# A change to a kernel

A Trainium2 kernel in Tile for eight cores. Each change is traced through the code before it is run; then its result is given, and at the end why.

## The inputs

From the reference program:

~~~python
kernel_name = 'mk_macaron_d1_jaxref_r8_f5131b'
~~~

The reference program's inputs, by name, type and shape, before any split over the cores:

~~~text
L0_attn_hidden_states: bfloat16 [4, 512, 256]
L0_attn_w_qkv: bfloat16 [768, 256]
L0_attn_w_o: bfloat16 [256, 256]
L0_ffn_Wg: bfloat16 [256, 8]
L0_ffn_w1: bfloat16 [8, 256, 1024]
L0_ffn_w2: bfloat16 [8, 1024, 256]
~~~

## The kernel

This version passes the check below.

~~~python
import ml_dtypes
import numpy as np
import concourse.bass as bass
import concourse.tile as tile
from concourse import mybir
from concourse.libnrt import (
    CoreAddress,
    get_dma_mask_from_physical,
    logical_to_physical_core_id,
)
F32 = mybir.dt.float32
BF = mybir.dt.bfloat16
ALU = mybir.AluOpType
AF = mybir.ActivationFunctionType
AX = mybir.AxisListType
E = 8
NS = 88
TS = 7 * NS
PIECES = [(q, min(128, TS - q)) for q in range(0, TS, 128)] + [(TS, NS)]
CAP = 640.0
NEG = -30000.0
def input_shard_spec():
    return {"L0_attn_hidden_states": (("core_a", "core_b"), None, None)}
def _tables():
    p = np.arange(128)
    us = (p[:, None] < p[None, :]).astype(np.float32)
    tri = np.where(p[None, :] <= p[:, None], 0.0, NEG)
    j = np.arange(NS)[None, :]
    bf = np.concatenate(
        [
            np.eye(128),
            1024.0 * np.eye(128) - us,
            tri,
            j - p[:, None],
            j - p[:, None] - 128,
            -np.ones((128, 128)),
            np.ones((128, 128)),
        ],
        axis=1,
    )
    core = np.zeros((8, 128, 44), np.float32)
    for c in range(8):
        b, h = c // 2, c % 2
        own = [4 * b + h, 4 * b + 3 - h]
        glob = [4 * (r // 2) + (r % 2 if t == 0 else 3 - r % 2) for r in range(8) for t in range(2)]
        for t in range(2):
            core[c, :, t * 16 : (t + 1) * 16] = [
                float(g < own[t] and not (t == 1 and g == own[0])) for g in glob
            ]
        core[c, :, 32] = h
        core[c, :, 33] = 1 - h
        core[c, :, 34] = 0.0 if h else NEG
        core[c, :, 35] = NEG if h else 0.0
        core[c, :, 36] = -((p % 32) == 16).astype(np.float32)
        core[c, :, 37] = p
        core[c, :, 38] = p + 128
        core[c, :, 39] = 1e-5
    return bf.astype(ml_dtypes.bfloat16), core
def _route(arm, rank):
    dst = logical_to_physical_core_id(arm.logical - arm.logical % 8 + rank, arm.node_id_4)
    a = CoreAddress.from_physical(dst)
    return dict(pid=a.pnc, routing_id=a.rid, dma_engine_mask=get_dma_mask_from_physical(arm.pa.phys, dst))
def kernel(tc: tile.TileContext, ins: dict, outs: list) -> None:
    nc = tc.nc
    x_d = ins["L0_attn_hidden_states"]
    wqkv_d = ins["L0_attn_w_qkv"]
    wo_d = ins["L0_attn_w_o"]
    wg_d = ins["L0_ffn_Wg"]
    w1_d = ins["L0_ffn_w1"]
    w2_d = ins["L0_ffn_w2"]
    out = outs[0]
    tb_np, core_np = _tables()
    tb_d = nc.inline_tensor(tb_np, name="tb")
    core_d = nc.inline_tensor(core_np, name="coretab")
    V, S, P, G = nc.vector, nc.scalar, nc.tensor, nc.gpsimd
    from contextlib import ExitStack
    with ExitStack() as st:
        const = st.enter_context(tc.sbuf_pool(name="const", bufs=1))
        wk = st.enter_context(tc.sbuf_pool(name="wk", bufs=2))
        ps = st.enter_context(tc.psum_pool(name="ps", bufs=1))
        turns = {}
        def bank(ring, shape, dt):
            k = turns[ring] = turns.get(ring, -1) + 1
            return ps.tile(shape, dt, tag=f"A{ring[k % len(ring)]}", bufs=1, name="pA")
        def pA(shape, dt=F32):
            return bank((0, 1, 2, 3, 4, 5), shape, dt)
        pA6 = pA
        def pM(shape, dt=F32):
            return bank((0, 1, 2), shape, dt)
        def pX(shape, dt=F32):
            return bank((3, 4, 5), shape, dt)
        def pC(shape, dt=F32):
            return ps.tile(shape, dt, tag="C", bufs=2, name="pC")
        fin = const.tile([128, 8, 2, 256], BF, name="fin")
        cntR = [const.tile([1, 8, 16], F32, name=f"cntR{i}") for i in range(2)]
        recvT = const.tile([128, 2, 256], BF, name="recvT")
        wB = [const.tile([128, 2048], BF, name=f"wB{e}") for e in range(E)]
        cc = st.enter_context(
            tc.collective(
                replica_groups=[list(range(8))],
                shared_outs=[fin[:], cntR[0][:], cntR[1][:], recvT[:]] + [w[:] for w in wB[2:]],
                sems=13,
            )
        )
        S.preload_act_table_set("natural_log_exp_and_others")
        pid = nc.sync.partition_id()
        h = pid % 2
        xt = const.tile([128, 2, 256], BF, name="xt")
        nc.sync.dma_start(xt[:, 0, :], x_d[0, bass.ds(h * 128, 128), :])
        nc.sync.dma_start(xt[:, 1, :], x_d[0, bass.ds(384 - h * 128, 128), :])
        tb = const.tile([128, tb_np.shape[1]], BF, name="tb")
        nc.scalar.dma_start(tb[:], tb_d[:, :])
        wg = const.tile([128, 2, E], BF, name="wg")
        nc.scalar.dma_start(wg[:], wg_d[:, :].rearrange("(c p) e -> p c e", p=128))
        ct = const.tile([128, 44], F32, name="ct")
        wA = [const.tile([128, 2048], BF, name=f"wA{e}") for e in range(E)]
        w1 = [[w[e][:, 0:1024].rearrange("p (c f) -> p c f", c=2) for w in (wA, wB)] for e in range(E)]
        w2 = [[w[e][:, 1024:2048].rearrange("p (k d) -> p k d", k=4) for w in (wA, wB)] for e in range(E)]
        wqkv = const.tile([128, 6, 256], BF, name="wqkv")
        wo = const.tile([128, 2, 256], BF, name="wo")
        loads = []
        def load(eng, e, own, hh):
            half = hh if own == 0 else 1 - hh
            loads.append(eng.dma_start(w1[e][own], w1_d[e, :, bass.ds(half * 512, 512)].rearrange("(c p) f -> p c f", p=128)))
            loads.append(eng.dma_start(w2[e][own], w2_d[e, bass.ds(half * 512, 512), :].rearrange("(k p) d -> p k d", p=128)))
        load(nc.sync, 0, 0, h)
        load(nc.sync, 0, 1, h)
        load(nc.sync, 1, 0, h)
        nc.sync.dma_start(ct[:], core_d[bass.ds(pid, 1), :, :].rearrange("o p f -> (o p) f"))
        load(nc.sync, 2, 0, h)
        load(nc.sync, 1, 1, h)
        for e in range(3, E):
            load(nc.sync, e, 0, h)
        for k in range(12, len(loads)):
            tc.add_manual_dep(
                loads[k].ins,
                loads[k - 3].ins.name,
                mybir.DependencyInfo(mybir.DependencyClass.Sync, mybir.DependencyReason.DATA),
                reason="leave the queues free for the sends",
            )
        def load_attention(after):
            for d in (
                nc.sync.dma_start(wqkv[:], wqkv_d[:, :].rearrange("(a p) f -> p a f", p=128)),
                nc.sync.dma_start(wo[:], wo_d[:, :].rearrange("(a p) f -> p a f", p=128)),
            ):
                tc.add_manual_dep(
                    d.ins,
                    after.ins.name,
                    mybir.DependencyInfo(mybir.DependencyClass.Sync, mybir.DependencyReason.DATA),
                    reason="behind the expert weights",
                )
        def send_weights(es):
            for arm in tc.SwitchCoreId([mybir.EngineType.Pool], n=128):
                rt = _route(arm, (arm.logical % 8) ^ 1)
                for e in es:
                    cc.remote_dma(wB[e][:], wA[e][:], remote_sem=cc.sems[5 + e], **rt)
                for e in es:
                    cc.wait_inc(cc.sems[5 + e], bin(rt["dma_engine_mask"]).count("1"), acquire=[wB[e][:]])
        ident = tb[:, 0:128]
        A0 = tb[:, 128:256]
        tri = tb[:, 256:384]
        iota = [tb[:, 384 + t * NS : 384 + (t + 1) * NS] for t in range(2)]
        o = 384 + 2 * NS
        nones = tb[:, o : o + 128]
        ones = tb[:, o + 128 : o + 256]
        eps = const.tile([128, 1], F32, name="eps")
        V.memset(eps[:], 1e-5)
        limit = const.tile([1, 1], F32, name="limit")
        V.memset(limit[:], 256.0 - NS)
        onesf = const.tile([1, 128], F32, name="onesf")
        V.memset(onesf[:], 1.0)
        ncs = const.tile([128, E], F32, name="ncs")
        pcs = pC([128, E])
        for c in range(2):
            P.matmul(pcs[:], lhsT=nones, rhs=wg[:, c, :], start=c == 0, stop=c == 1)
        V.tensor_copy(ncs[:], pcs[:])
        wqp = const.tile([128, 2, 4, 128], BF, name="wqp")
        wkp = const.tile([128, 2, 4, 128], BF, name="wkp")
        wvT = const.tile([128, 2, 256], BF, name="wvT")
        woT = const.tile([128, 2, 256], BF, name="woT")
        va = const.tile([128, 4, 16, 17], BF, name="va")
        Mp = const.tile([128, 4, 4, 4, 32], BF, name="Mp")
        rep = [const.tile([128, 2, 8], F32, name=f"rep{i}") for i in range(2)]
        V.memset(wqp[:], 0.0)
        for i in range(2):
            V.memset(rep[i][:], 3.0e38)
        V.memset(wkp[:], 0.0)
        V.memset(va[:, :, :, 16:17], 1.0)
        V.memset(Mp[:], 0.0)
        def order(first, then):
            tc.add_manual_dep(
                then.ins,
                first.ins.name,
                mybir.DependencyInfo(mybir.DependencyClass.NoSync, mybir.DependencyReason.DATA),
                reason="program order",
            )
        def warm(n, first=None):
            if n:
                pw = pA([128, 512])
                for _ in range(n):
                    m = P.matmul(pw[:], lhsT=wqp[:, 0, 0, :], rhs=wqp[:, 0, :, :], start=True, stop=True)
                    if first is not None:
                        order(first, m)
        def stats():
            mv = wk.tile([128, 2, 2], F32, name="mv")
            rs = wk.tile([128, 2], F32, name="rs")
            def one(t, src):
                stt = wk.tile([128, 6], F32, name="stt")
                V.bn_stats(stt[:], src)
                V.bn_aggr(mv[:, t, :], stt[:])
                S.activation(rs[:, t : t + 1], mv[:, t, 1:2], AF.Ln, bias=eps)
                S.activation(rs[:, t : t + 1], rs[:, t : t + 1], AF.Exp, scale=-0.5)
            return mv, rs, one
        def normalise(t, src, dst, mv, rs):
            return V.tensor_scalar(dst[:, t, :], src[:, t, :], mv[:, t, 0:1], rs[:, t : t + 1], ALU.subtract, ALU.mult)
        def transpose_tile(t, src, dst, copy):
            pt = pA([128, 2, 128], BF)
            for c in range(2):
                P.transpose(pt[:, c, :], src[:, t, c * 128 : (c + 1) * 128], ident)
            copy(dst[:, :, t * 128 : (t + 1) * 128], pt[:])
        def moe_start():
            xT = wk.tile([128, 2, 256], BF, name="xT")
            plg = pC([128, 2, E])
            lg = wk.tile([128, 2, E], F32, name="lg")
            mv, rs, one = stats()
            plast = [None]
            def tile_(t, xb, src):
                transpose_tile(t, xb, xT, S.copy)
                for c in range(2):
                    plast[0] = P.matmul(plg[:, t, :], lhsT=xT[:, c, t * 128 : (t + 1) * 128], rhs=wg[:, c, :], start=c == 0, stop=c == 1)
                one(t, src)
                V.scalar_tensor_tensor(lg[:, t, :], ncs[:], mv[:, t, 0:1], plg[:, t, :], ALU.mult, ALU.add)
            return lg, mv, rs, tile_, plast
        def moe(i, xb, x_res, finish, hooks, start):
            T = f"m{i}"
            lg, mv, rs, _, plast = start
            warm(3, plast[0])
            mx = wk.tile([128, 2, 8], F32, name="mx")
            lgr = wk.tile([128, 2, E], F32, name="lgr")
            un = wk.tile([128, 2, E], BF, name="un")
            xn = wk.tile([128, 2, 256], BF, name="xn")
            for t in range(2):
                V.max(mx[:, t, :], lg[:, t, :])
            V.tensor_copy(rep[i][:, :, 0:2], mx[:, :, 0:2])
            for t in range(2):
                V.match_replace(lgr[:, t, :], rep[i][:, t, :], lg[:, t, :], -3.0e38)
            sel = V.tensor_scalar(un[:], lgr[:], -2.9e38, None, ALU.is_gt)
            for t in range(2):
                order(sel, normalise(t, xb, xn, mv, rs))
            pcum = pA([128, 3, 2, E])
            P.matmul(pcum[:, 0, 0, :], lhsT=A0, rhs=un[:, 0, :], start=True, stop=True)
            P.matmul(pcum[:, 0, 1, :], lhsT=A0, rhs=un[:, 1, :], start=True, stop=False)
            P.matmul(pcum[:, 0, 1, :], lhsT=nones, rhs=un[:, 0, :], start=False, stop=True)
            P.matmul(pcum[0:1, 1, :, :], lhsT=nones[:, 0:1], rhs=un[:], start=True, stop=True)
            for t in range(2):
                P.matmul(pcum[0:1, 2, 0, :], lhsT=nones[:, 0:1], rhs=un[:, t, :], start=t == 0, stop=t == 1)
            rk = wk.tile([128, 2, E], BF, name="rk")
            V.tensor_copy(rk[:], pcum[:, 0, :, :])
            warm(2)
            cnt = const.tile([1, 16], F32, name="cnt" + T)
            S.activation(cnt[:], pcum[0:1, 1, :, :].rearrange("p t e -> p (t e)"), AF.Copy, bias=128.0)
            over = const.tile([1, E + 1], F32, name="over" + T)
            S.activation(over[:, 0:E], pcum[0:1, 2, 0, :], AF.Relu, bias=limit[:], accum_out=over[:, E : E + 1])
            flag = nc.values_load(over[:, E : E + 1].bitcast(mybir.dt.int32))
            inc = cc.remote_dma_broadcast_einops(cntR[i][:], cnt[:], remote_sem=cc.sems[i], repeat="R p f -> S p R f")
            cc.wait_inc(cc.sems[i], inc, acquire=[cntR[i][:]])
            Gh = wk.tile([128, 2, E, NS], BF, name="Gh", bufs=1)
            for q in range(2):
                for t in range(2):
                    onehot = V.tensor_tensor(
                        Gh[:, t, q * 4 : q * 4 + 4, :],
                        iota[t].unsqueeze(1).to_broadcast([128, 4, NS]),
                        rk[:, t, q * 4 : q * 4 + 4].unsqueeze(2).to_broadcast([128, 4, NS]),
                        ALU.is_equal,
                    )
            W = V if i == 0 else G
            if "sends" in hooks:
                hooks["sends"]()
            xg = wk.tile([128, 2, E, NS], BF, name="xg", bufs=1)
            for q in range(2):
                for c in range(2):
                    pg = pA([128, 4, NS])
                    for t in range(2):
                        P.matmul(pg[:], lhsT=xn[:, t, c * 128 : (c + 1) * 128], rhs=Gh[:, t, q * 4 : q * 4 + 4, :], start=t == 0, stop=t == 1)
                    if c == 0:
                        S.copy(xg[:, c, q * 4 : q * 4 + 4, :], pg[:])
                    else:
                        V.tensor_copy(xg[:, c, q * 4 : q * 4 + 4, :], pg[:])
            ex = wk.tile([128, 2, E], F32, name="ex")
            sm = wk.tile([128, 2], F32, name="sm")
            W.tensor_tensor(ex[:], lg[:], mx[:, :, 0:1].to_broadcast([128, 2, E]), ALU.subtract)
            for t in range(2):
                S.activation(ex[:, t, :], ex[:, t, :], AF.Exp, scale=rs[:, t : t + 1], accum_out=sm[:, t : t + 1])
            gate = wk.tile([128, 2, E], F32, name="gate")
            lpos = wk.tile([128, 2, E], F32, name="lpos")
            gpos = wk.tile([128, 2, E], F32, name="gpos")
            pr = wk.tile([1, 2, E, 16], F32, name="pr")
            def gates():
                order(onehot, V.reciprocal(sm[:], sm[:]))
                W.tensor_tensor(gate[:], ex[:], sm[:].unsqueeze(2).to_broadcast([128, 2, E]), ALU.mult)
                W.tensor_scalar(gate[:], gate[:], 0.5, None, ALU.mult)
                W.tensor_tensor(lpos[:], rk[:], ct[:, 37:39].unsqueeze(2).to_broadcast([128, 2, E]), ALU.add)
                for t in range(2):
                    W.tensor_tensor(
                        pr[:, t, :, :],
                        cntR[i][:].rearrange("o r (t e) -> o e (r t)", e=E),
                        ct[0:1, t * 16 : (t + 1) * 16].unsqueeze(1).to_broadcast([1, E, 16]),
                        ALU.mult,
                    )
            NP = len(PIECES)
            ysb = [wk.tile([128, 256], BF, name=f"ysb{p}", bufs=1) for p in range(NP)]
            GT = wk.tile([128, 2, NP, 128], BF, name="GT", bufs=1)
            yT = wk.tile([128, 2, TS], BF, name="yT", bufs=1)
            hTs = {}
            last = [None]
            def up(e, hf):
                if hf == 0:
                    hTs[e] = wk.tile([128, 8, NS], BF, name="hT", bufs=3)
                ph = pA([128, 4, NS])
                for f in range(4):
                    for c in range(2):
                        P.matmul(ph[:, f, :], lhsT=w1[e][hf][:, c, f * 128 : f * 128 + 128], rhs=xg[:, c, e, :], start=c == 0, stop=c == 1)
                if hf == 0:
                    last[0] = S.activation(hTs[e][:, 0:4, :], ph[:], AF.Relu)
                else:
                    V.tensor_scalar(hTs[e][:, 4:8, :], ph[:], 0.0, None, ALU.max)
            def down(e):
                py = pA([128, 2, NS])
                for c in range(2):
                    for f in range(8):
                        P.matmul(py[:, c, :], lhsT=w2[e][f // 4][:, f % 4, c * 128 : (c + 1) * 128], rhs=hTs[e][:, f, :], start=f == 0, stop=f == 7)
                S.copy(yT[:, :, e * NS : (e + 1) * NS], py[:])
            def turn(p):
                q, n = PIECES[p]
                py = pA([128, 2, 128], BF)
                for c in range(2):
                    P.transpose(py[0:n, c, :], yT[:, c, q : q + n], ident)
                V.tensor_copy(ysb[p][0:n, :], py[0:n, :, :].rearrange("s c d -> s (c d)"))
            def down_last(e):
                py = pA([NS, 256])
                for f in range(8):
                    P.matmul(py[:], lhsT=hTs[e][:, f, :], rhs=w2[e][f // 4][:, f % 4, :], start=f == 0, stop=f == 7)
                S.copy(ysb[NP - 1][0:NS, :], py[:])
            acc = [None, None]
            Gw = wk.tile([128, 2, E, NS], BF, name="Gw", bufs=1)
            def weights():
                off = wk.tile([1, 16], F32, name="off")
                V.tensor_reduce(off[:], pr[:].rearrange("o t e k -> o (t e) k"), AX.X, ALU.add)
                poff = pA([128, 2, E])
                P.matmul(poff[:].rearrange("p t e -> p (t e)"), lhsT=onesf[:], rhs=off[:], start=True, stop=True)
                V.tensor_tensor(gpos[:], poff[:], lpos[:], ALU.add)
                V.scalar_tensor_tensor(gate[:], gpos[:], CAP, gate[:], ALU.is_lt, ALU.mult)
            def gweights(t, q):
                Q = slice(q * 4, q * 4 + 4)
                W.tensor_tensor(Gw[:, t, Q, :], Gh[:, t, Q, :], gate[:, t, Q].unsqueeze(2).to_broadcast([128, 4, NS]), ALU.mult)
            def gtrans(t, ps_):
                pgt = pA([128, len(ps_), 128], BF)
                G2 = Gw[:, t, :, :].rearrange("p e s -> p (e s)")
                n = 128 if ps_[-1] < NP - 1 else NS
                for j, p in enumerate(ps_):
                    q = PIECES[p][0]
                    P.transpose(pgt[0:n, j, :], G2[:, q : q + n], ident)
                S.copy(GT[0:n, t, ps_[0] : ps_[-1] + 1, :], pgt[0:n, :, :])
            def combine(p):
                n = PIECES[p][1]
                for t in range(2):
                    if acc[t] is None:
                        acc[t] = pC([128, 256])
                    P.matmul(acc[t][:], lhsT=GT[0:n, t, p, :], rhs=ysb[p][0:n, :], start=p == 0, stop=p == NP - 1)
            def overflow():
                with tc.If(flag > 0):
                    xnT = wk.tile([128, 2, 256], BF, name="xnT", bufs=1)
                    for t in range(2):
                        transpose_tile(t, xn, xnT, S.copy)
                    mk = wk.tile([128, 2, E], F32, name="mk", bufs=1)
                    V.tensor_scalar(mk[:], lpos[:], NS - 0.5, None, ALU.is_gt)
                    V.tensor_tensor(mk[:], mk[:], gate[:], ALU.mult)
                    ov = wk.tile([1, E], F32, name="ov", bufs=1)
                    V.scalar_tensor_tensor(ov[:], iota[0][0:1, 0:E], 1.0 / 1024, over[:, 0:E], ALU.mult, ALU.add)
                    om = wk.tile([1, 8], F32, name="om", bufs=1)
                    oi = wk.tile([1, 8], mybir.dt.uint32, name="oi", bufs=1)
                    V.max(om[:], ov[:])
                    V.max_index(oi[:], om[:], ov[:])
                    og = wk.tile([1, E], F32, name="og", bufs=1)
                    oc = wk.tile([1, 1], F32, name="oc", bufs=1)
                    on = wk.tile([1, 1], mybir.dt.int32, name="on", bufs=1)
                    V.tensor_scalar(og[:], over[:, 0:E], 0.5, None, ALU.is_gt)
                    V.tensor_reduce(oc[:], og[:], AX.X, ALU.add)
                    V.tensor_copy(on[:], oc[:])
                    count = nc.values_load(on[:], min_val=0, max_val=E)
                    with tc.For_i(0, count, 1) as k:
                        e = nc.values_load(
                            oi[:, bass.ds(k, 1)].bitcast(mybir.dt.int32),
                            engines=[mybir.EngineType.SP, mybir.EngineType.DVE],
                            min_val=0,
                            max_val=E - 1,
                        )
                        u1 = wk.tile([128, 2, 1024], BF, name="u1", bufs=1)
                        u2 = wk.tile([128, 8, 256], BF, name="u2", bufs=1)
                        nc.sync.dma_start(u1[:], w1_d[bass.ds(e, 1), :, :].rearrange("o (c p) f -> p (o c) f", p=128))
                        nc.sync.dma_start(u2[:], w2_d[bass.ds(e, 1), :, :].rearrange("o (k p) d -> p (o k) d", p=128))
                        me = wk.tile([128, 2], F32, name="me", bufs=1)
                        V.tensor_copy(me[:].unsqueeze(2), mk[:, :, bass.ds(e, 1)])
                        hO = wk.tile([128, 8, 256], BF, name="hO", bufs=1)
                        for q in range(4):
                            ph = pA([128, 2, 256])
                            for f in range(2):
                                for c in range(2):
                                    P.matmul(ph[:, f, :], lhsT=u1[:, c, (q * 2 + f) * 128 : (q * 2 + f + 1) * 128], rhs=xnT[:, c, :], start=c == 0, stop=c == 1)
                            S.activation(hO[:, q * 2 : q * 2 + 2, :], ph[:], AF.Relu)
                        for t in range(2):
                            py = pA([128, 256])
                            for f in range(8):
                                P.matmul(py[:], lhsT=hO[:, f, t * 128 : (t + 1) * 128], rhs=u2[:, f, :], start=f == 0, stop=f == 7)
                            yO = wk.tile([128, 256], BF, name="yO", bufs=1)
                            S.activation(yO[:], py[:], AF.Copy, scale=me[:, t : t + 1])
                            P.matmul(acc[t][:], lhsT=ident, rhs=yO[:], start=False, stop=True, skip_group_check=True)
            late = i == 0
            GW, TA, TB, C0 = (2, 3, 5, 5) if late else (0, 2, 3, 4)
            todo = []
            done = 0
            up(0, 0)
            up(0, 1)
            for e in range(E):
                if e + 1 < E:
                    up(e + 1, 0)
                    if not late:
                        up(e + 1, 1)
                if e == 0:
                    gates()
                if e >= C0:
                    for p in todo:
                        combine(p)
                    todo = []
                while done < NP - 1 and PIECES[done][0] + PIECES[done][1] <= e * NS:
                    turn(done)
                    todo.append(done)
                    done += 1
                if e + 1 < E:
                    down(e)
                else:
                    down_last(e)
                if late and e + 1 < E:
                    up(e + 1, 1)
                if e == GW:
                    weights()
                    gweights(0, 0)
                    if not late:
                        gweights(1, 0)
                        gweights(0, 1)
                        gweights(1, 1)
                elif late and GW < e < GW + 4:
                    gweights(*[None, (1, 0), (0, 1), (1, 1)][e - GW])
                if e == TA:
                    gtrans(0, [0, 1])
                    gtrans(1, [0, 1])
                if e == TB:
                    gtrans(0, [2, 3, 4])
                    gtrans(1, [2, 3, 4])
                    gtrans(0, [5])
                    gtrans(1, [5])
                if e in hooks:
                    hooks[e](last[0])
            for p in todo:
                combine(p)
            combine(NP - 1)
            overflow()
            for t in range(2):
                finish(t, acc[t])
        def attn_weights(js, pA=pA):
            for j in js:
                dst = (wqp, wkp, wvT, woT)[j]
                pt = pA([128, 2, 256], BF)
                for c in range(2):
                    for a in range(2):
                        src = wo[:, a, :] if j == 3 else wqkv[:, j * 2 + a, :]
                        P.transpose(pt[:, c, a * 128 : (a + 1) * 128], src[:, c * 128 : (c + 1) * 128], ident)
                if j < 2:
                    dv = dst[:].rearrange("p c g (r j) -> p (c g r) j", j=32)[:, :, 0:16]
                    sv = pt[:].rearrange("p c (n j) -> p (c n) j", j=16)
                    if j == 0:
                        S.mul(dv, sv, 0.25)
                    else:
                        S.copy(dv, sv)
                else:
                    S.copy(dst[:], pt[:])
        x1 = const.tile([128, 2, 256], F32, name="x1")
        mv1, rs1, one1 = stats()
        def fin1(t, acc):
            V.tensor_tensor(x1[:, t, :], acc[:], xt[:, t, :], ALU.add)
            one1(t, x1[:, t, :])
        with tc.manual_schedule(engines={mybir.EngineType.Pool}):
            start = moe_start()
            for t in range(2):
                start[3](t, xt, xt[:, t, :])
            moe(0, xt, xt, fin1, {"sends": lambda: send_weights(range(2, E)), 5: load_attention}, start)
        xn1 = const.tile([128, 2, 256], BF, name="xn1")
        xn1T = const.tile([128, 2, 256], BF, name="xn1T")
        lo, hi = (0, 1), (2, 3)
        def bias(rs_, pool=None):
            pb = {}
            for r in rs_:
                pb[r] = (pool or pA)([128, 4, 128])
                P.matmul(pb[r][:], lhsT=ident, rhs=tri.unsqueeze(1).to_broadcast([128, 4, 128]), start=True, stop=False, skip_group_check=True)
            return pb
        attn_weights((0, 1))
        pb0 = bias(lo, pC)
        warm(4)
        for t in range(2):
            normalise(t, x1, xn1, mv1, rs1)
            transpose_tile(t, xn1, xn1T, S.copy if t == 0 else V.tensor_copy)
        attn_weights((2, 3))
        for arm in tc.SwitchCoreId([mybir.EngineType.Pool], n=128):
            rt = _route(arm, (arm.logical % 8) ^ 1)
            cc.remote_dma(recvT[:], xn1T[:], remote_sem=cc.sems[2], **rt)
            cc.wait_inc(cc.sems[2], bin(rt["dma_engine_mask"]).count("1"), acquire=[recvT[:]])
        qT = const.tile([128, 4, 256], BF, name="qT")
        kT = const.tile([128, 4, 4, 128], BF, name="kT")
        negone = ct[:, 36:37]
        def kproj(half, gg, pA=pA):
            srcT = xn1T if half == 0 else recvT
            pk = pA([128, 2, 256])
            for g2 in range(2):
                for c in range(2):
                    P.matmul(pk[:, g2, :], lhsT=wkp[:, c, gg * 2 + g2, :], rhs=srcT[:, c, :], start=c == 0, stop=c == 1)
            dk = kT[:, gg * 2 : gg * 2 + 2, half * 2 : half * 2 + 2, :].rearrange("p g t k -> p g (t k)")
            if half == 0:
                V.tensor_scalar(dk, pk[:], negone, None, ALU.add)
            else:
                S.activation(dk, pk[:], AF.Identity, bias=negone)
        def vproj(half, pA=pA):
            srcT = xn1T if half == 0 else recvT
            pv = pA([128, 2, 256])
            for t in range(2):
                for c in range(2):
                    P.matmul(pv[:, t, :], lhsT=srcT[:, c, t * 128 : (t + 1) * 128], rhs=wvT[:, c, :], start=c == 0, stop=c == 1)
            S.copy(va[:, half * 2 : half * 2 + 2, :, 0:16], pv[:].rearrange("p t (n j) -> p t n j", j=16))
        def qproj(gg):
            pq = pA([128, 2, 256])
            for g2 in range(2):
                for c in range(2):
                    P.matmul(pq[:, g2, :], lhsT=wqp[:, c, gg * 2 + g2, :], rhs=xn1T[:, c, :], start=c == 0, stop=c == 1)
            S.copy(qT[:, gg * 2 : gg * 2 + 2, :], pq[:])
        for gg in range(2):
            kproj(0, gg)
            qproj(gg)
        X_, Y_ = slice(0, 128), slice(128, 256)
        mT = const.tile([128, 4, 4], F32, name="mT")
        qV = const.tile([128, 4, 128], BF, name="qV")
        kV = const.tile([128, 4, 128], BF, name="kV")
        vaV = const.tile([128, 16, 17], BF, name="vaV")
        hp = nc.gpsimd.partition_id() % 2
        vK = 3 - hp
        vQ = (1 - hp) * 128
        G.tensor_copy(qV[:], qT[:, :, bass.ds(vQ, 128)])
        def sbank(r, masked, pool=pM):
            if masked:
                return bias((r,), pool)[r]
            return pool([128, 4, 128])
        def run(*jobs, idle=None):
            if idle is not None:
                idle = idle[jobs[0][1] // 2]
            for g in range(4):
                for pb, r, lq, kt_, masked in jobs:
                    R = slice(32 * r, 32 * r + 32)
                    P.matmul(pb[:, g, :], lhsT=lq(R, g), rhs=kt_(R, g), start=not masked, stop=(g == 3) if masked else True, skip_group_check=masked)
                if idle is not None:
                    R = slice(64, 96) if jobs[0][1] < 2 else slice(0, 32)
                    P.matmul(idle.bank[:, 272:400], lhsT=wqp[R, 0, 0, :], rhs=wqp[R, 0, 1, :], start=True, stop=True, skip_group_check=True)
        def top(pb, dst, r):
            V.tensor_reduce(dst(r), pb[:], AX.X, ALU.max)
        def turn_max(n):
            pm = pM([128, 4, 128], BF)
            for g in range(4):
                P.transpose(pm[:, g, :], Mp[:, n, g, :, :].rearrange("p r j -> p (r j)"), ident)
            return pm
        def qaug(n, pm, src):
            dst = const.tile([128, 4, 128], BF, name=f"qa{n}")
            V.tensor_tensor(dst[:], pm[:], src, ALU.add)
            return dst
        def xjob(r, kt_, qa):
            return (pX([128, 4, 128]), r, kt_, lambda R, g: qa[R, g, :], False)
        def expo(job, masked):
            PT = wk.tile([128, 4, 128], BF, name="PT", bufs=12)
            S.activation(PT[:], job[0][:], AF.Exp)
            if masked:
                G.affine_select(PT[:], PT[:], pattern=[[0, 4], [1, 128]], compare_op=ALU.is_ge, fill=0.0, base=0, channel_multiplier=-1)
            return PT
        def pv(o, r, *pts):
            for g in range(4):
                hd = 4 * g + r
                for n, (PT, vr) in enumerate(pts):
                    P.matmul(o.o[:, hd, :], lhsT=PT[:, g, :], rhs=vr(hd), start=n == 0, stop=n == len(pts) - 1)
        class Acc:
            def __init__(self):
                self.bank = pC([128, 512])
                self.o = self.bank[:, 0:272].rearrange("p (n j) -> p n j", j=17)
            def hot(self, n):
                for _ in range(n):
                    P.matmul(self.bank[:, 272:512], lhsT=wqp[:, 0, 0, :], rhs=wqp[:, 0, :, :].rearrange("p g r -> p (g r)")[:, 0:240], start=True, stop=True, skip_group_check=True)
        def kt(n):
            return lambda R, g: kT[R, g, n, :]
        def qt(sl):
            return lambda R, g: qT[R, g, sl]
        def vrow(n):
            return lambda hd: va[:, n, hd, :]
        def mdst(n):
            return lambda r: Mp[:, n, :, r, 16]
        kVf = lambda R, g: kV[R, g, :]
        qVf = lambda R, g: qV[R, g, :]
        mY = lambda r: mT[:, :, r]
        oS = const.tile([128, 2, 16, 17], F32, name="oS")
        oW = const.tile([128, 2, 16, 17], F32, name="oW")
        mX = const.tile([128, 4, 4], F32, name="mX")
        al = const.tile([128, 4, 4, 4], F32, name="al")
        ET = mybir.EngineType
        def scaled(eng, dst, src, n):
            eng.tensor_tensor(dst, src, al[:, n, :, :].rearrange("p g r -> p (g r)").unsqueeze(2).to_broadcast([128, 16, 17]), ALU.mult)
        vV = lambda hd: vaV[:, hd, :]
        with tc.manual_schedule(engines={ET.PE, ET.DVE, ET.Activation, ET.Pool}):
            turns[(0, 1, 2, 3, 4, 5)] = 5
            turns[(0, 1, 2)] = turns[(3, 4, 5)] = 2
            run(*[(pb0[r], r, qt(Y_), kt(1), True) for r in lo])
            b1 = {r: sbank(r, True, pA6) for r in hi}
            run(*[(b1[r], r, qt(Y_), kt(1), True) for r in hi])
            b2 = {r: sbank(r, False, pA6) for r in range(4)}
            for rs_ in (lo, hi):
                run(*[(b2[r], r, qt(Y_), kt(0), False) for r in rs_])
            for r in lo:
                top(pb0[r], mdst(1), r)
            for r in hi:
                top(b1[r], mdst(1), r)
            kproj(1, 0, pC)
            kproj(1, 1, pC)
            G.tensor_copy(kV[:].unsqueeze(2), kT[:, :, bass.ds(vK, 1), :])
            bx = {r: sbank(r, True) for r in lo}
            run(*[(bx[r], r, qt(X_), kt(0), True) for r in lo])
            vproj(0, pC)
            vproj(1, pC)
            for r in range(4):
                top(b2[r], mY, r)
            V.tensor_tensor(Mp[:, 1, :, :, 16], Mp[:, 1, :, :, 16], mT[:], ALU.max)
            pm = turn_max(1)
            bx[2] = sbank(2, True)
            top(bx[0], mdst(0), 0)
            qaY = qaug(1, pm, qT[:, :, Y_])
            top(bx[1], mdst(0), 1)
            yx, yy, xx, vv, pp = {}, {}, {}, {}, {}
            oY, oX = Acc(), Acc()
            j = {r: xjob(r, kt(0), qaY) for r in lo}
            run(*j.values(), idle=(oY, oX))
            for r in lo:
                yx[r] = expo(j[r], False)
            G.tensor_copy(vaV[:].unsqueeze(1), va[:, bass.ds(vK, 1), :, :])
            def step(r, sb, lq, kS, masked, dst, kX, qa, xmask, res):
                jx = xjob(r ^ 1, kX, qa)
                run((sb, r, lq, kS, masked), jx, idle=(oY, oX))
                res[r ^ 1] = expo(jx, xmask)
                return lambda: top(sb, dst, r)
            for r in hi:
                step(r, bx.get(r) or sbank(r, True), qt(X_), kt(0), True, mdst(0), kt(0), qaY, False, yx)()
            t_ = step(0, sbank(0, False), qVf, kVf, False, mdst(2), kt(1), qaY, True, yy)
            pm = turn_max(0)
            t_()
            qaX = qaug(0, pm, qT[:, :, X_])
            step(1, sbank(1, False), qVf, kVf, False, mdst(2), kt(1), qaY, True, yy)()
            step(2, sbank(2, False), qVf, kVf, False, mdst(2), kt(1), qaY, True, yy)()
            pv(oY, 1, (yx[1], vrow(0)), (yy[1], vrow(1)))
            step(3, sbank(3, False), qVf, kVf, False, mdst(2), kt(1), qaY, True, yy)()
            pv(oY, 0, (yx[0], vrow(0)), (yy[0], vrow(1)))
            t_ = step(0, sbank(0, False), qt(Y_), kt(2), False, mY, kt(0), qaX, True, xx)
            pm = turn_max(2)
            t_()
            qaV = qaug(2, pm, qV[:])
            step(1, sbank(1, False), qt(Y_), kt(2), False, mY, kt(0), qaX, True, xx)()
            pv(oY, 3, (yx[3], vrow(0)), (yy[3], vrow(1)))
            step(2, sbank(2, False), qt(Y_), kt(2), False, mY, kt(0), qaX, True, xx)()
            pv(oY, 2, (yx[2], vrow(0)), (yy[2], vrow(1)))
            step(3, sbank(3, False), qt(Y_), kt(2), False, mY, kt(0), qaX, True, xx)()
            V.tensor_tensor(mT[:], mT[:], Mp[:, 1, :, :, 16], ALU.max)
            V.scalar_tensor_tensor(Mp[:, 3, :, :, 16], Mp[:, 2, :, :, 16], ct[:, 35:36], mT[:], ALU.add, ALU.max)
            j = {r: xjob(r, kVf, qaV) for r in lo}
            run(*j.values(), idle=(oY, oX))
            for r in lo:
                vv[r] = expo(j[r], False)
            V.scalar_tensor_tensor(mX[:], Mp[:, 2, :, :, 16], ct[:, 34:35], Mp[:, 0, :, :, 16], ALU.add, ALU.max)
            V.tensor_tensor(al[:, 1, :, :], Mp[:, 1, :, :, 16], Mp[:, 3, :, :, 16], ALU.subtract)
            V.tensor_tensor(al[:, 0, :, :], Mp[:, 0, :, :, 16], mX[:], ALU.subtract)
            V.scalar_tensor_tensor(al[:, 2, :, :], Mp[:, 2, :, :, 16], ct[:, 34:35], mX[:], ALU.add, ALU.subtract)
            V.scalar_tensor_tensor(al[:, 3, :, :], Mp[:, 2, :, :, 16], ct[:, 35:36], Mp[:, 3, :, :, 16], ALU.add, ALU.subtract)
            S.activation(al[:], al[:], AF.Exp)
            pm = turn_max(3)
            qaP = qaug(3, pm, qT[:, :, Y_])
            scaled(V, oS[:, 1, :, :], oY.o, 1)
            pv(oX, 1, (xx[1], vrow(0)))
            pv(oX, 0, (xx[0], vrow(0)))
            j = {r: xjob(r, kVf, qaV) for r in hi}
            run(*j.values(), idle=(oY, oX))
            for r in hi:
                vv[r] = expo(j[r], False)
            pv(oX, 3, (xx[3], vrow(0)))
            pv(oX, 2, (xx[2], vrow(0)))
            scaled(V, oS[:, 0, :, :], oX.o, 0)
            oV = Acc()
            j = {r: xjob(r, kt(2), qaP) for r in lo}
            run(*j.values(), idle=None)
            for r in lo:
                pp[r] = expo(j[r], False)
            for r in range(4):
                pv(oV, r, (vv[r], vV))
            j = {r: xjob(r, kt(2), qaP) for r in hi}
            run(*j.values(), idle=None)
            for r in hi:
                pp[r] = expo(j[r], False)
        attn = const.tile([128, 2, 256], BF, name="attn")
        rc = const.tile([128, 2, 16], F32, name="rc")
        attnT = const.tile([128, 2, 256], BF, name="attnT")
        x2 = const.tile([128, 2, 256], F32, name="x2")
        x2b = const.tile([128, 2, 256], BF, name="x2b")
        def project(t):
            V.reciprocal(rc[:, t, :], oS[:, t, :, 16])
            V.tensor_tensor(
                attn[:, t, :].rearrange("p (n j) -> p n j", j=16), oS[:, t, :, 0:16], rc[:, t, :].unsqueeze(2).to_broadcast([128, 16, 16]), ALU.mult
            )
            transpose_tile(t, attn, attnT, S.copy)
            pos[t] = pA([128, 256])
            for c in range(2):
                P.matmul(pos[t][:], lhsT=attnT[:, c, t * 128 : (t + 1) * 128], rhs=woT[:, c, :], start=c == 0, stop=c == 1)
        pos = [None, None]
        scaled(V, oW[:, 0, :, :], oV.o, 2)
        V.tensor_tensor(oS[:, 0, :, :], oS[:, 0, :, :], oW[:, 0, :, :], ALU.add)
        scaled(V, oW[:, 1, :, :], oV.o, 3)
        V.tensor_tensor(oS[:, 1, :, :], oS[:, 1, :, :], oW[:, 1, :, :], ALU.add)
        oP = Acc()
        start2 = moe_start()
        for r in range(4):
            pv(oP, r, (pp[r], vrow(2)))
        project(0)
        V.tensor_tensor(oS[:, 1, :, :], oP.o, oS[:, 1, :, :], ALU.add)
        project(1)
        for t in range(2):
            V.tensor_tensor(x2b[:, t, :], pos[t][:], x1[:, t, :], ALU.add)
            start2[3](t, x2b, x2b[:, t, :])
        for t in range(2):
            V.tensor_tensor(x2[:, t, :], pos[t][:], x1[:, t, :], ALU.add)
        G.memset(fin[:, 1:8, :, :], 0.0)
        def fin2(t, acc):
            V.tensor_tensor(fin[:, 0, t, :], acc[:], x2[:, t, :], ALU.add)
            for arm in tc.SwitchCoreId([mybir.EngineType.Pool], n=128):
                r = arm.logical % 8
                if r:
                    cc.remote_dma(fin[:, r, t, :], fin[:, 0, t, :], remote_sem=cc.sems[3 + t], **_route(arm, 0))
                else:
                    tot = 0
                    for q in range(1, 8):
                        src = logical_to_physical_core_id(arm.logical + q, arm.node_id_4)
                        tot += bin(get_dma_mask_from_physical(src, arm.pa.phys)).count("1")
                    cc.wait_inc(cc.sems[3 + t], tot, acquire=[fin[:, :, t, :]])
        moe(1, x2b, x2, fin2, {}, start2)
        ov = out[:, :, :].rearrange("b (t p) d -> p b t d", p=128)
        for t in range(2):
            with tc.If(pid == 0):
                for hh in range(2):
                    tt = hh if t == 0 else 3 - hh
                    nc.sync.dma_start(ov[:, :, tt, :], fin[:, hh::2, t, :])
~~~

## The check

Each version is built for the chip and then run in the instruction-level simulator with its race detector on. The run must end, and the outputs must be finite and agree with the reference within bounds. A version can fail by a data race, a semaphore race, a deadlock, NaN or inf, wrong values, a read of memory that it has not written, or a refusal by the build. The simulator fills memory that was never written with NaN and refuses most reads of bytes that still belong to an earlier tile. Tile gives a tile its slot at its first write; tiles of one tag take their slots in the order in which the code first writes them, while other ready work may be reordered; a deadlock over slots is found when the kernel is built. The race detector takes semaphore waits and drains, with what follows from them, as order. Queue order serves between TensorE's matmuls and transposes, except in the row-tile case below; on another engine it does not order a compute instruction's write after an earlier compute instruction's read, whatever the distance. It also counts as data races, when nothing orders them, two engines on one PSUM bank and 32-partition quadrant, reads included; two matmuls from different row tiles of one tiling mode into one bank and quadrant; and two Pool instructions in which different Q7 cores both read or both write the same 16 partitions, the cores being counted from each operand's start partition. A wait on an engine's compute instruction covers its earlier compute instructions. Most reads of SBUF or PSUM bytes last written under another tensor's name are refused, padding included.

## Change 1, to the kernel above

~~~diff
--- before.py
+++ after.py
@@ -253,10 +253,10 @@
             P.matmul(pcum[:, 0, 1, :], lhsT=nones, rhs=un[:, 0, :], start=False, stop=True)
             P.matmul(pcum[0:1, 1, :, :], lhsT=nones[:, 0:1], rhs=un[:], start=True, stop=True)
             for t in range(2):
-                P.matmul(pcum[0:1, 2, 0, :], lhsT=nones[:, 0:1], rhs=un[:, t, :], start=t == 0, stop=t == 1)
+                counted = P.matmul(pcum[0:1, 2, 0, :], lhsT=nones[:, 0:1], rhs=un[:, t, :], start=t == 0, stop=t == 1)
             rk = wk.tile([128, 2, E], BF, name="rk")
             V.tensor_copy(rk[:], pcum[:, 0, :, :])
-            warm(2)
+            warm(2, counted)
             cnt = const.tile([1, 16], F32, name="cnt" + T)
             S.activation(cnt[:], pcum[0:1, 1, :, :].rearrange("p t e -> p (t e)"), AF.Copy, bias=128.0)
             over = const.tile([1, E + 1], F32, name="over" + T)
@@ -741,8 +741,8 @@
         for t in range(2):
             V.tensor_tensor(x2b[:, t, :], pos[t][:], x1[:, t, :], ALU.add)
             start2[3](t, x2b, x2b[:, t, :])
-        for t in range(2):
-            V.tensor_tensor(x2[:, t, :], pos[t][:], x1[:, t, :], ALU.add)
+            S.copy(x2[:, t, :], pos[t][:])
+            G.tensor_tensor(x2[:, t, :], x2[:, t, :], x1[:, t, :], ALU.add)
         G.memset(fin[:, 1:8, :, :], 0.0)
         def fin2(t, acc):
             V.tensor_tensor(fin[:, 0, t, :], acc[:], x2[:, t, :], ALU.add)
~~~

### Trace

1. The diff, in order.
 - Hunk 1a: the last count matmul into `pcum[0:1, 2, 0, :]` gets the name `counted`. Operands, flags and bank are unchanged.
 - Hunk 1b: `warm(2, counted)` adds a NoSync edge from `counted` to two filler matmuls on a `pA` bank.
 - Hunk 2: the two late DVE adds into `x2` go. Each t trip now has `S.copy(x2[:, t, :], pos[t][:])` and an in-place `G.tensor_tensor` with `x1`. This touches `pos[0]`, `pos[1]` (ring A banks), `x2`, `x1`, and the ACT and Pool queues. No tag, shape or semaphore index changes.

2. Is `counted` bound and of the right kind? The loop runs t=0 (start True, stop False), then t=1 (start False, stop True), so the name holds the t=1 matmul. `order(first, m)` reads `first.ins.name` and `m.ins`. `plast[0]`, passed to `warm(3, plast[0])`, is likewise a `P.matmul` result. The helper is used in its own form.

3. Can the new edge close a cycle? `counted` is written before `warm`, both are on TensorE, and `counted` depends only on `un`, `nones` and `pcum`'s slot. `pw` is the next ring turn after `pcum`, so it takes another bank of the six. Its release depends on readers of a tile six turns back, all earlier in the code. Nothing before `counted` needs the fillers. Every edge points forward, so there is no cycle.

4. Do the fillers still write safely? `pw` is a full `[128, 512]` fp32 tile, one bank, with `start=True` both times and no reader. `wqp` is zeroed by memset and later filled, so it is initialized. `pcum` is not touched by them, so its evacuation by DVE (`rk`) and ACT (`cnt`, `over`) is as before.

5. Hunk 2, legality. ACT reads fp32 PSUM and writes fp32 SBUF: allowed. The Pool add has operands `x2`, `x2`, `x1`, all `const` SBUF fp32 tiles of `[128, 256]` per t; none is PSUM, which GpSimd could not touch. Shapes agree. Copy sits in every activation set according to the Trainium skill's ScalarE page, so no table question arises.

6. Can DVE and ACT meet in `pos[t]`'s bank? `V.tensor_tensor(x2b[:, t, :], pos[t][:], ...)` and `S.copy(..., pos[t][:])` read one bank and all four quadrants. The Trainium skill's PSUM page counts even read against read as a collision. Nothing in the data orders two reads. However, both go through the same tile, and Tile serializes any same-bank pair of two engines within a tensor. So a semaphore wait stands between them.

7. Is `pos[t]` still live at the new read? Ring turns: transpose for `project(0)`, `pos[0]`, transpose for `project(1)`, `pos[1]`, then one transpose in each `start2[3]` call. That is six turns on six banks. For t=0 the copy follows the fifth turn; for t=1 the sixth. The next turn is `warm(3, ...)` in `moe(1)`, which takes the first transpose's bank, and the following `pcum` takes `pos[0]`'s, after the release by its ACT reader. No earlier tile's bank is read, and the slot waits point backwards.

8. Ordering of `x2`. ACT writes `x2[:, t]`, Pool reads and rewrites it, DVE reads it in `fin2`. Tile places a wait on each crossing, ACT to Pool and Pool to DVE. `x1` was written by DVE in `fin1`, well before. Halves t=0 and t=1 are disjoint.

9. Could the Q7 cores disagree? All operands start at partition 0 and span 128, so core k handles partitions 16k to 16k+15 for input and output alike. Neighbouring Pool work, `G.memset(fin[:, 1:8, :, :], 0.0)` and the `W = G` operations of `moe(1)`, also starts at partition 0. No different cores share a 16-partition group.

10. Could the Pool adds stall something circularly? They wait for ACT, which waits for `project`'s matmuls; those depend on attention whose remote wait was issued earlier on Pool. The later Pool broadcast of `cnt` depends on `moe(1)` routing, not the reverse. `G.memset` still precedes that broadcast in the code, and peers cannot reach `fin2` before receiving it. The added delay makes no new cross-core wait.

11. Values. ACT copies fp32 and Pool adds fp32, giving the same `pos + x1` as before. `x2b` is computed by the unchanged line. No low-precision accumulation is introduced.

12. Weighing: no fault is found. The riskiest new access is the ACT read of `pos[t]` beside DVE's; step 6 closes it through the shared tile's same-bank tracking. The forecast is a pass, with small doubt left over Pool scheduling around `fin`.

Verdict before the run: it passes the check (chance of passing: 88 in 100).

### Result

The version passed the check.

## Why change 1 passed

A near version deadlocked:

~~~text
concourse.bass_interp.DeadlockException: Deadlock detected!
Tile pA_3238 (needed by I-3239, InstMatmult from kernel.py::251) is waiting for a slot of tag 'A1' of pool 'ps' (bufs=1); all of that tag's slots are held by pA_3182.
If the tiles on a line above must be live at the same time, raise bufs= for their tag or give some of them another tag.
Core 0, ins I-3240, InstMatmult from kernel.py::252 deadlocked waiting for instruction I-3239, InstMatmult from kernel.py::251 to start in instruction I-3240
Core 0, ins I-3241, InstMatmult from kernel.py::253 deadlocked waiting for instruction I-3240, InstMatmult from kernel.py::252 to start in instruction I-3241
[cut]
~~~

From that version to this one:

~~~diff
--- before.py
+++ after.py
@@ -274,6 +274,4 @@
                         ALU.is_equal,
                     )
-            if "residual" in hooks:
-                hooks["residual"](onehot)
             W = V if i == 0 else G
             if "sends" in hooks:
@@ -744,4 +742,6 @@
             V.tensor_tensor(x2b[:, t, :], pos[t][:], x1[:, t, :], ALU.add)
             start2[3](t, x2b, x2b[:, t, :])
+            S.copy(x2[:, t, :], pos[t][:])
+            G.tensor_tensor(x2[:, t, :], x2[:, t, :], x1[:, t, :], ALU.add)
         G.memset(fin[:, 1:8, :, :], 0.0)
         def fin2(t, acc):
@@ -757,8 +757,5 @@
                         tot += bin(get_dma_mask_from_physical(src, arm.pa.phys)).count("1")
                     cc.wait_inc(cc.sems[3 + t], tot, acquire=[fin[:, :, t, :]])
-        def residual(after):
-            for t in range(2):
-                order(after, V.tensor_tensor(x2[:, t, :], pos[t][:], x1[:, t, :], ALU.add))
-        moe(1, x2b, x2, fin2, {"residual": residual}, start2)
+        moe(1, x2b, x2, fin2, {}, start2)
         ov = out[:, :, :].rearrange("b (t p) d -> p b t d", p=128)
         for t in range(2):
~~~

The place most likely to break is when `pos[0]` gives its bank back. `turns[(0, 1, 2, 3, 4, 5)] = 5` starts the ring again; `b1` and `b2` take A0 to A5. Then the transpose in `project(0)` takes A0, `pos[0]` A1, the transpose in `project(1)` A2, `pos[1]` A3, and the two `start2[3]` transposes A4 and A5. In `moe(1)`, `warm(3, plast[0])` takes A0 and `pcum` takes A1, each tag having `bufs=1`. So `pcum` needs every reader of `pos[0]` finished.

This version reads it in `V.tensor_tensor(x2b...)` and `S.copy(x2[:, t, :], pos[t][:])`, both before `moe(1)` and neither depending on it. The later Pool add reads only SBUF, so it does not hold the bank.

The near version put the last read in `residual`, with `order(after, ...)` behind `onehot`. `onehot` needs `rk`, `rk` needs `pcum`, and `pcum` needs A1: a cycle. The message shows the slot part of it: I-3239, the first `pcum` matmul, waits for tag 'A1', held by pA_3182, which by the count above is `pos[0]`; the path back through `onehot` is read from the code. The deciding rule, that a slot is granted at first write once its earlier tile is released, comes from the check's text and the message.

The DVE and ACT reads of one bank are kept apart by Tile's same-bank tracking.

The trace in hindsight. The forecast was right. Step 7 decided it: six turns on six banks, `pcum` taking `pos[0]`'s bank, and all readers of that bank placed earlier. Step 12 ranked step 6 above it, but the near version's failure lies in step 7.

Step 10 is false in "whose remote wait was issued earlier on Pool": that `cc.wait_inc` has no `block_collective=True`, so it executes nothing and holds no engine; later accesses to `recvT` wait for the count. Step 10's conclusion of no cycle stands without it.

Step 10 also leans on code order for `G.memset` before the broadcast, though other ready work may be reordered. The pass settles that doubt for the simulator only, as it does the bank sharing of step 6. A chip run is not run.

To carry over. When a read of a PSUM tile from a rotating single-slot ring is moved, count the turns to the tile that next takes its bank, and check that the read does not depend, through an added order edge or data, on that later tile.
